# A change to a kernel

A Trainium2 kernel in raw Bass. Each change is traced through the code before it is run; then its result is given, and at the end why.

## The inputs

From the reference program:

~~~python
kernel_name = 'mk_dlrm_tower_d1_rec_r8_5defe3'
~~~

The reference program's inputs, by name, type and shape:

~~~text
r_bottom_output: float32 [512, 128]
ids: int32 [512, 26]
tbl_0: float32 [125000, 128]
tbl_1: float32 [12500, 128]
tbl_2: float32 [1000, 128]
tbl_3: float32 [12500, 128]
tbl_4: float32 [12500, 128]
tbl_5: float32 [1000, 128]
tbl_6: float32 [12500, 128]
tbl_7: float32 [12500, 128]
tbl_8: float32 [1250, 128]
tbl_9: float32 [1000, 128]
tbl_10: float32 [12500, 128]
tbl_11: float32 [1000, 128]
tbl_12: float32 [1250, 128]
tbl_13: float32 [1000, 128]
tbl_14: float32 [1250, 128]
tbl_15: float32 [12500, 128]
tbl_16: float32 [1250, 128]
tbl_17: float32 [12500, 128]
tbl_18: float32 [1000, 128]
tbl_19: float32 [1250, 128]
tbl_20: float32 [1000, 128]
tbl_21: float32 [1250, 128]
tbl_22: float32 [1000, 128]
tbl_23: float32 [1000, 128]
tbl_24: float32 [1250, 128]
tbl_25: float32 [1250, 128]
W_top1: float32 [479, 512]
b_top1: float32 [512]
W_top2: float32 [512, 256]
b_top2: float32 [256]
W_top3: float32 [256, 1]
~~~

## The kernel

This version passes the check below.

~~~python
from contextlib import ExitStack
import concourse.bass as bass
from concourse import mybir
FP32 = mybir.dt.float32
ALU = mybir.AluOpType
ACT = mybir.ActivationFunctionType
def dlrm_program(nc, bottom, ids, tables, W1, b1, W2, b2, W3, y_out):
    P = 128
    B, D = bottom.shape
    TABLES = len(tables)
    F = TABLES + 1
    TILES = B // P
    FS = 32
    GS = P // FS
    GROUPS = P // GS
    H1, H2 = W2.shape
    N1, N2 = H1 // P, H2 // P
    TU = 4
    xunits = [list(range(f, min(f + TU, F))) for f in range(0, F, TU)]
    NX = len(xunits)
    XA = [u for u in range(NX) if u % 2 == 0]
    XV = [u for u in range(NX) if u % 2 == 1]
    GB = 4
    GU = 2 * GB
    NG = GROUPS // GU
    CH = 3
    rows = [F - 1 - CH * m for m in range(F // CH)]
    first_row = [sum(rows[:m]) for m in range(len(rows))]
    KZ = sum(rows)
    ctx = ExitStack()
    with ctx:
        def sb(name, shape, dt=FP32):
            return ctx.enter_context(nc.sbuf_tensor(name, shape, dt))
        def pb(name, shape):
            return ctx.enter_context(nc.psum_tensor(name, shape, FP32))
        def sem(name):
            return ctx.enter_context(nc.semaphore(name))
        idx = sb("idx", [P, TILES, TABLES], mybir.dt.int32)
        feat = sb("feat", [P, TILES, F, D])
        featT = sb("featT", [D, B, FS])
        bottomT = sb("bottomT", [D, B])
        ident = sb("ident", [P, P])
        z = sb("z", [F, 2, F, P])
        zT = sb("zT", [P, 2, CH, P])
        w1z = sb("w1z", [P, CH, H1])
        w1b = sb("w1b", [D, H1])
        w2 = sb("w2", [P, N1, H2])
        w3 = sb("w3", [P, N2])
        b1c = sb("b1c", [P, N1])
        b2c = sb("b2c", [P, N2])
        h1 = sb("h1", [P, N1, P])
        h2 = sb("h2", [P, N2, P])
        y = sb("y", [1, B])
        psX = [pb(f"psX{i}", [P, TU, P]) for i in range(2)]
        psG = [pb(f"psG{i}", [P, 2, 512]) for i in range(2)]
        psL = [pb(f"psL{i}", [P, 4, P]) for i in range(2)]
        idx_in = sem("idx_in")
        bottom_in = sem("bottom_in")
        rows_in = [[sem(f"rows_in_{t}_{u}") for u in range(NX)] for t in range(TILES)]
        w1_zeroed = sem("w1_zeroed")
        weights_in = sem("weights_in")
        ident_zeroed = sem("ident_zeroed")
        ident_made = sem("ident_made")
        pads_zeroed = sem("pads_zeroed")
        xposed = sem("xposed")
        xcopied_a = sem("xcopied_a")
        xcopied_v = sem("xcopied_v")
        gram_done = sem("gram_done")
        zcopied_a = sem("zcopied_a")
        zcopied_v = sem("zcopied_v")
        packed = [sem(f"packed_{i}") for i in range(2)]
        l1_done = sem("l1_done")
        h1_a = sem("h1_a")
        h1_v = sem("h1_v")
        l2_done = sem("l2_done")
        h2_a = sem("h2_a")
        h2_v = sem("h2_v")
        l3_done = sem("l3_done")
        y_made = sem("y_made")
        y_out_done = sem("y_out_done")
        block = ctx.enter_context(nc.Block())
        PACKS = len(rows)
        def gram_block(n, s):
            v = psG[n % 2][FS * s:FS * s + F, :, 0:GB * GS * F]
            return v.rearrange("i k (g s j) -> i s j k g", g=GB, s=GS)[:, s]
        def z_block(t, n, s):
            b0 = GS * GU * (n % NG)
            v = z[:, t % 2, :, b0:b0 + GS * GU].rearrange("i j (k g s) -> i s j k g", k=2, s=GS)
            return v[:, s]
        @block.sync
        def _(sp):
            sp.dma_start(idx[:], ids.rearrange("(t p) f -> p t f", p=P)).then_inc(idx_in, 16)
            sp.dma_start(feat[:, :, 0, :], bottom.rearrange("(t p) d -> p t d", p=P)).then_inc(bottom_in, 16)
            sp.dma_start(w1b[:], W1[W1.shape[0] - D:, :]).then_inc(weights_in, 16)
            sp.dma_start(w2[:], W2.rearrange("(k p) n -> p k n", p=P)).then_inc(weights_in, 16)
            with nc.allow_non_contiguous_dma(reason="a bias or a weight column over partitions"):
                sp.dma_start(w3[:], W3.rearrange("(k p) o -> p (k o)", p=P)).then_inc(weights_in, 16)
                sp.dma_start(b1c[:], b1.rearrange("(k p) -> p k", p=P)).then_inc(weights_in, 16)
                sp.dma_start(b2c[:], b2.rearrange("(k p) -> p k", p=P)).then_inc(weights_in, 16)
            sp.wait_ge(w1_zeroed, 1)
            start = 0
            for i in range(F - 1):
                n = F - 1 - i
                p0 = first_row[i // CH] + rows[i // CH] - n
                sp.dma_start(w1z[p0:p0 + n, i % CH, :], W1[start:start + n, :]).then_inc(weights_in, 16)
                start += n
            for t in range(TILES):
                sp.wait_ge(zcopied_a, 2 * NG * (t + 1))
                sp.wait_ge(zcopied_v, 2 * NG * (t + 1))
                if t >= 2:
                    sp.wait_ge(l1_done, t - 1)
                for m in range(PACKS):
                    sp.dma_start(zT[first_row[m]:first_row[m] + rows[m], t % 2, :, :],
                                 z[CH * m + 1:F, t % 2, CH * m:CH * m + CH, :]).then_inc(packed[t % 2], 16)
            sp.wait_ge(y_made, TILES)
            sp.dma_start(y_out.rearrange("b o -> o b"), y[0:1, :]).then_inc(y_out_done, 16)
            sp.wait_ge(y_out_done, 16)
        @block.gpsimd
        def _(pool):
            nc.gpsimd.memset(ident[:], 0.0).then_inc(ident_zeroed, 1)
            pool.wait_ge(ident_zeroed, 1)
            nc.gpsimd.affine_select(out=ident[:], in_=ident[:], compare_op=ALU.not_equal, fill=1.0, base=0,
                                    pattern=[[-1, P]], channel_multiplier=1).then_inc(ident_made, 1)
            pool.wait_ge(idx_in, 16)
            for t in range(TILES):
                for u, unit in enumerate(xunits):
                    for f in unit:
                        if f:
                            nc.gpsimd.indirect_dma_start(
                                feat[:, t, f, :], None, tables[f - 1],
                                bass.IndirectOffsetOnAxis(idx[:, t, f - 1:f], 0)).then_inc(rows_in[t][u], 16)
        @block.tensor
        def _(pe):
            pe.wait_ge(ident_made, 1)
            pe.wait_ge(bottom_in, 16)
            for t in range(TILES):
                for u, unit in enumerate(xunits):
                    n = NX * t + u
                    pe.wait_ge(rows_in[t][u], 16 * sum(f > 0 for f in unit))
                    if n >= 2:
                        before = (n - 2) % NX
                        done, mine = (xcopied_a, XA) if before in XA else (xcopied_v, XV)
                        pe.wait_ge(done, len(mine) * ((n - 2) // NX) + mine.index(before) + 1)
                    for k, f in enumerate(unit):
                        last = nc.tensor.transpose(psX[n % 2][:, k, :], feat[:, t, f, :], ident[:])
                    last.then_inc(xposed, 1)
                pe.wait_ge(xcopied_a, len(XA) * (t + 1))
                pe.wait_ge(xcopied_v, len(XV) * (t + 1))
                if t == 0:
                    pe.wait_ge(pads_zeroed, 1)
                for v in range(NG):
                    n = NG * t + v
                    if n >= 2:
                        pe.wait_ge(zcopied_a, 2 * (n - 1))
                        pe.wait_ge(zcopied_v, 2 * (n - 1))
                    for g in range(GU):
                        out = psG[n % 2][:, g // GB, (g % GB) * GS * F:(g % GB + 1) * GS * F]
                        b0 = P * t + GS * (GU * v + g)
                        last = nc.tensor.matmul(out, featT[:, b0:b0 + GS, :].rearrange("d s f -> d (s f)"),
                                                featT[:, b0:b0 + GS, 0:F], start=True, stop=True)
                    last.then_inc(gram_done, 1)
                if t == 0:
                    pe.wait_ge(weights_in, 16 * (5 + F - 1))
                if t >= 1:
                    pe.wait_ge(h2_a, t)
                    pe.wait_ge(y_made, t)
                pe.wait_ge(packed[t % 2], 16 * PACKS * (t // 2 + 1))
                for o in range(N1):
                    for c in range(CH):
                        nc.tensor.matmul(psL[o // 2][:, o % 2, :], w1z[0:KZ, c, P * o:P * (o + 1)], zT[0:KZ, t % 2, c, :],
                                         start=(c == 0), stop=False)
                    last = nc.tensor.matmul(psL[o // 2][:, o % 2, :], w1b[:, P * o:P * (o + 1)],
                                            bottomT[:, P * t:P * (t + 1)], start=False, stop=True)
                last.then_inc(l1_done, 1)
                pe.wait_ge(h1_a, 2 * (t + 1))
                pe.wait_ge(h1_v, 2 * (t + 1))
                for o in range(N2):
                    for c in range(N1):
                        last = nc.tensor.matmul(psL[o][:, 2, :], w2[:, c, P * o:P * (o + 1)],
                                                h1[:, c, :], start=(c == 0), stop=(c == N1 - 1))
                last.then_inc(l2_done, 1)
                pe.wait_ge(h2_a, t + 1)
                pe.wait_ge(h2_v, t + 1)
                for c in range(N2):
                    last = nc.tensor.matmul(psL[1][0:1, 3, :], w3[:, c:c + 1], h2[:, c, :],
                                            start=(c == 0), stop=(c == N2 - 1))
                last.then_inc(l3_done, 1)
        def featT_slots(t, unit):
            return featT[:, P * t:P * (t + 1), unit[0]:unit[-1] + 1]
        @block.scalar
        def _(act):
            for t in range(TILES):
                for u in XA:
                    n = NX * t + u
                    act.wait_ge(xposed, n + 1)
                    k = len(xunits[u])
                    if u == 0:
                        nc.scalar.activation(bottomT[:, P * t:P * (t + 1)], psX[n % 2][:, 0, :], ACT.Copy)
                    nc.scalar.activation(featT_slots(t, xunits[u]),
                                         psX[n % 2][:, 0:k, :].rearrange("d f b -> d b f"),
                                         ACT.Copy).then_inc(xcopied_a, 1)
                for v in range(NG):
                    n = NG * t + v
                    act.wait_ge(gram_done, n + 1)
                    if v == 0 and t >= 2:
                        act.wait_ge(packed[t % 2], 16 * PACKS * (t // 2))
                    for s in (0, 1):
                        nc.scalar.activation(z_block(t, n, s), gram_block(n, s), ACT.Copy).then_inc(zcopied_a, 1)
                act.wait_ge(l1_done, t + 1)
                if t == 0:
                    act.wait_ge(weights_in, 16 * (5 + F - 1))
                for o in (0, 1):
                    nc.scalar.activation(h1[:, o, :], psL[o // 2][:, o % 2, :], ACT.Relu, bias=b1c[:, o:o + 1]).then_inc(h1_a, 1)
                act.wait_ge(l2_done, t + 1)
                nc.scalar.activation(h2[:, 0, :], psL[0][:, 2, :], ACT.Relu, bias=b2c[:, 0:1]).then_inc(h2_a, 1)
        @block.vector
        def _(dve):
            nc.vector.memset(w1z[:], 0.0).then_inc(w1_zeroed, 1)
            nc.vector.memset(featT[:, :, F:FS], 0.0).then_inc(pads_zeroed, 1)
            for t in range(TILES):
                for u in XV:
                    n = NX * t + u
                    dve.wait_ge(xposed, n + 1)
                    k = len(xunits[u])
                    nc.vector.tensor_copy(featT_slots(t, xunits[u]),
                                          psX[n % 2][:, 0:k, :].rearrange("d f b -> d b f")).then_inc(xcopied_v, 1)
                for v in range(NG):
                    n = NG * t + v
                    dve.wait_ge(gram_done, n + 1)
                    if v == 0 and t >= 2:
                        dve.wait_ge(packed[t % 2], 16 * PACKS * (t // 2))
                    for s in (2, 3):
                        nc.vector.tensor_copy(z_block(t, n, s), gram_block(n, s)).then_inc(zcopied_v, 1)
                dve.wait_ge(l1_done, t + 1)
                if t == 0:
                    dve.wait_ge(weights_in, 16 * (5 + F - 1))
                for o in (2, 3):
                    nc.vector.tensor_scalar(h1[:, o, :], psL[o // 2][:, o % 2, :], b1c[:, o:o + 1], 0.0,
                                            ALU.add, ALU.max).then_inc(h1_v, 1)
                dve.wait_ge(l2_done, t + 1)
                nc.vector.tensor_scalar(h2[:, 1, :], psL[1][:, 2, :], b2c[:, 1:2], 0.0,
                                        ALU.add, ALU.max).then_inc(h2_v, 1)
                dve.wait_ge(l3_done, t + 1)
                nc.vector.tensor_copy(y[0:1, P * t:P * (t + 1)], psL[1][0:1, 3, :]).then_inc(y_made, 1)
def kernel(**inputs):
    import numpy as _np
    import concourse.bacc as _bacc
    from concourse import mybir as _mybir
    from concourse.bass_utils import run_bass_kernel_spmd as _run
    nc = _bacc.Bacc("TRN2", target_bir_lowering=False, num_devices=1)
    table_names = [f"tbl_{i}" for i in range(26)]
    arrays, args = {}, {}
    for name in ["r_bottom_output", "ids", *table_names, "W_top1", "b_top1", "W_top2", "b_top2", "W_top3"]:
        a = _np.ascontiguousarray(inputs[name])
        arrays[f"in_{name}"] = a
        args[name] = nc.dram_tensor(f"in_{name}", a.shape, _mybir.dt.from_np(a.dtype), kind="ExternalInput").ap()
    y = nc.dram_tensor("out_y", (inputs["ids"].shape[0], 1), _mybir.dt.float32, kind="ExternalOutput").ap()
    dlrm_program(nc, args["r_bottom_output"], args["ids"], [args[n] for n in table_names], args["W_top1"],
                 args["b_top1"], args["W_top2"], args["b_top2"], args["W_top3"], y)
    r = _run(nc, [arrays], core_ids=[0])
    return r.results[0]["out_y"]
~~~

## The check

Each version is built for the chip and then run in the instruction-level simulator with its race detector on. The run must end, and the outputs must be finite and agree with the reference within bounds. A version can fail by a data race, a semaphore race, a deadlock, NaN or inf, wrong values, a read of memory that it has not written, or a refusal by the build. The simulator fills memory that was never written with NaN and refuses most reads of bytes that still belong to an earlier tile. The race detector takes semaphore waits and drains, with what follows from them, as order. Queue order serves between TensorE's matmuls and transposes, except in the row-tile case below; on another engine it does not order a compute instruction's write after an earlier compute instruction's read, whatever the distance. It also counts as data races, when nothing orders them, two engines on one PSUM bank and 32-partition quadrant, reads included; two matmuls from different row tiles of one tiling mode into one bank and quadrant; and two Pool instructions in which different Q7 cores both read or both write the same 16 partitions, the cores being counted from each operand's start partition. A wait on an engine's compute instruction covers its earlier compute instructions. Most reads of SBUF or PSUM bytes last written under another tensor's name are refused, padding included.

## Change 1, to the kernel above

~~~diff
--- before.py
+++ after.py
@@ -2,6 +2,8 @@
 import concourse.bass as bass
 from concourse import mybir
 FP32 = mybir.dt.float32
+FP32R = mybir.dt.float32r
+INT32 = mybir.dt.int32
 ALU = mybir.AluOpType
 ACT = mybir.ActivationFunctionType
 def dlrm_program(nc, bottom, ids, tables, W1, b1, W2, b2, W3, y_out):
@@ -15,18 +17,72 @@
     GROUPS = P // GS
     H1, H2 = W2.shape
     N1, N2 = H1 // P, H2 // P
+    NR = 8
+    small = [f for f in range(1, F) if tables[f - 1].shape[0] <= NR * P]
+    Q = tables[small[0] - 1].shape[0] // NR
+    assert all(tables[f - 1].shape[0] == NR * Q for f in small)
+    BY_ACT = [2 if j % 2 else 1 for j in range(len(small))]
+    slots = [1, 2, 3, 0] + list(range(4, F))
+    slot_of = {f: s for s, f in enumerate(slots)}
+    LATE = 3
+    gathered = [f for f in range(F) if f not in small]
+    xunits = [[0, 4, 5], [7, 8], [9, 11, 13], [15, 16, 17], [18, 20, 22], [25, 26], [1, 2]]
+    assert sorted(sum(xunits, [])) == gathered
+    NX = len(xunits)
     TU = 4
-    xunits = [list(range(f, min(f + TU, F))) for f in range(0, F, TU)]
-    NX = len(xunits)
-    XA = [u for u in range(NX) if u % 2 == 0]
-    XV = [u for u in range(NX) if u % 2 == 1]
+    order = [f for unit in xunits for f in unit]
+    place = {f: k for k, f in enumerate(order)}
     GB = 4
     GU = 2 * GB
     NG = GROUPS // GU
+    gunits = [(t, GU * v, GU, 0, F) for t in range(TILES - 1) for v in range(NG)]
+    gunits += [(TILES - 1, GU * v, GU, LATE, F) for v in range(NG)]
+    gunits += [(TILES - 1, 0, GROUPS, 0, LATE)]
     CH = 3
     rows = [F - 1 - CH * m for m in range(F // CH)]
     first_row = [sum(rows[:m]) for m in range(len(rows))]
     KZ = sum(rows)
+    PACKS = len(rows)
+    def w1_row(f, g):
+        return f * (F - 1) - f * (f - 1) // 2 + g - f - 1
+    def w1_pieces():
+        pieces = []
+        for i in range(F - 1):
+            p0 = first_row[i // CH] - (CH * (i // CH) + 1)
+            for j in range(i + 1, F):
+                r = w1_row(min(slots[i], slots[j]), max(slots[i], slots[j]))
+                last = pieces[-1] if pieces else None
+                if last and last[2] == i % CH and last[3] + last[1] == p0 + j and last[0] + last[1] == r:
+                    pieces[-1] = (last[0], last[1] + 1, last[2], last[3])
+                else:
+                    pieces.append((r, 1, i % CH, p0 + j))
+        return pieces
+    W1P = w1_pieces()
+    WEIGHTS = 5 + len(W1P)
+    plan = [("ids", 0), ("ids", 1)]
+    for j in range(len(small)):
+        plan.append(("small", j))
+        if j + 2 < len(small):
+            plan.append(("ids", j + 2))
+        if j >= 4:
+            plan += [("xpose", 0, u) for u in range(2 * (j - 4), min(2 * (j - 3), NX))]
+    plan += [("gram", 0)] + [("xpose", 1, u) for u in range(NX)] + [("layers", 0)]
+    for t in range(1, TILES - 1):
+        plan += [("gram", t)]
+        if t + 1 < TILES - 1:
+            plan += [("xpose", t + 1, u) for u in range(NX)]
+        plan += [("layers", t)]
+    last = TILES - 1
+    plan = [x for x in plan if x != ("layers", last - 1)]
+    plan += [("xpose", last, u) for u in range(NX - 1)] + [("gram", last), ("layers", last - 1),
+             ("xpose", last, NX - 1), ("gram late", last), ("layers", last)]
+    xsteps = [x for x in plan if x[0] in ("ids", "small", "xpose")]
+    def copier(x):
+        return "dve" if x[0] == "xpose" and x[2] % 2 else "act"
+    def copies_by(engine, x):
+        return sum(copier(y) == engine for y in xsteps[:xsteps.index(x) + 1])
+    def fills(x):
+        return sum(y[0] != "small" for y in xsteps[:xsteps.index(x) + 1])
     ctx = ExitStack()
     with ctx:
         def sb(name, shape, dt=FP32):
@@ -35,11 +91,22 @@
             return ctx.enter_context(nc.psum_tensor(name, shape, FP32))
         def sem(name):
             return ctx.enter_context(nc.semaphore(name))
-        idx = sb("idx", [P, TILES, TABLES], mybir.dt.int32)
-        feat = sb("feat", [P, TILES, F, D])
+        idx = sb("idx", [P, TILES, TABLES], INT32)
+        ids_r = sb("ids_r", [P, TILES, TABLES], FP32R)
+        ident = sb("ident", [P, P])
+        ident_r = sb("ident_r", [P, P], FP32R)
+        row_int = sb("row_int", [P, NR], INT32)
+        row = sb("row", [P, NR])
+        minus_row = sb("minus_row", [P, NR])
+        feat = sb("feat", [P, 2, len(order), D])
+        whole = sb("whole", [Q, 2, NR, D])
+        hi = sb("hi", [Q, 2, NR, D], FP32R)
+        lo = sb("lo", [Q, 2, NR, D], FP32R)
+        ids_all = sb("ids_all", [P, 2, B])
+        distance = sb("distance", [P, B])
+        onehot = sb("onehot", [P, NR, B], FP32R)
         featT = sb("featT", [D, B, FS])
         bottomT = sb("bottomT", [D, B])
-        ident = sb("ident", [P, P])
         z = sb("z", [F, 2, F, P])
         zT = sb("zT", [P, 2, CH, P])
         w1z = sb("w1z", [P, CH, H1])
@@ -55,14 +122,24 @@
         psG = [pb(f"psG{i}", [P, 2, 512]) for i in range(2)]
         psL = [pb(f"psL{i}", [P, 4, P]) for i in range(2)]
         idx_in = sem("idx_in")
-        bottom_in = sem("bottom_in")
+        bottom_in = [sem(f"bottom_in_{i}") for i in range(2)]
         rows_in = [[sem(f"rows_in_{t}_{u}") for u in range(NX)] for t in range(TILES)]
+        whole_in = [sem(f"whole_in_{i}") for i in range(2)]
         w1_zeroed = sem("w1_zeroed")
         weights_in = sem("weights_in")
         ident_zeroed = sem("ident_zeroed")
         ident_made = sem("ident_made")
+        row_numbered = sem("row_numbered")
+        row_made = sem("row_made")
+        ids_r_made = sem("ids_r_made")
         pads_zeroed = sem("pads_zeroed")
-        xposed = sem("xposed")
+        hi_made = sem("hi_made")
+        lo_made = sem("lo_made")
+        distance_made = sem("distance_made")
+        onehot_a = sem("onehot_a")
+        onehot_v = sem("onehot_v")
+        onehot_used = sem("onehot_used")
+        xfilled = sem("xfilled")
         xcopied_a = sem("xcopied_a")
         xcopied_v = sem("xcopied_v")
         gram_done = sem("gram_done")
@@ -78,99 +155,165 @@
         l3_done = sem("l3_done")
         y_made = sem("y_made")
         y_out_done = sem("y_out_done")
+        xcopied = {"act": xcopied_a, "dve": xcopied_v}
         block = ctx.enter_context(nc.Block())
-        PACKS = len(rows)
         def gram_block(n, s):
-            v = psG[n % 2][FS * s:FS * s + F, :, 0:GB * GS * F]
-            return v.rearrange("i k (g s j) -> i s j k g", g=GB, s=GS)[:, s]
-        def z_block(t, n, s):
-            b0 = GS * GU * (n % NG)
-            v = z[:, t % 2, :, b0:b0 + GS * GU].rearrange("i j (k g s) -> i s j k g", k=2, s=GS)
-            return v[:, s]
+            _, _, products, j0, j1 = gunits[n]
+            part = psG[n % 2][FS * s:FS * s + F]
+            if products == GU:
+                v = part[:, :, 0:GB * GS * (j1 - j0)]
+                return v.rearrange("i k (g s j) -> i s j k g", g=GB, s=GS)[:, s]
+            v = part[:, 0, 0:products * GS * (j1 - j0)]
+            return v.rearrange("i (g s j) -> i s j g", g=products, s=GS)[:, s]
+        def z_block(n, s):
+            t, g0, products, j0, j1 = gunits[n]
+            v = z[:, t % 2, j0:j1, GS * g0:GS * (g0 + products)]
+            if products == GU:
+                return v.rearrange("i j (k g s) -> i s j k g", k=2, s=GS)[:, s]
+            return v.rearrange("i j (g s) -> i s j g", s=GS)[:, s]
+        def units_of(t, late):
+            return [n for n, g in enumerate(gunits) if g[0] == t and (g[2] != GU) == late]
+        def featT_slots(t, unit):
+            s = [slot_of[f] for f in unit]
+            step = s[1] - s[0]
+            assert s == list(range(s[0], s[-1] + 1, step))
+            return featT[:, P * t:P * (t + 1), s[0]:s[-1] + 1:step]
         @block.sync
         def _(sp):
+            def load_whole(j):
+                if j >= 2:
+                    sp.wait_ge(lo_made, j - 1)
+                sp.dma_start(whole[:, j % 2], tables[small[j] - 1].rearrange("(q r) d -> q r d", r=NR)
+                             ).then_inc(whole_in[j % 2], 16)
+            def load_bottom(t):
+                if t >= 2:
+                    sp.wait_ge(xfilled, fills(("xpose", t - 2, 0)))
+                sp.dma_start(feat[:, t % 2, place[0]], bottom[P * t:P * (t + 1), :]).then_inc(bottom_in[t % 2], 16)
             sp.dma_start(idx[:], ids.rearrange("(t p) f -> p t f", p=P)).then_inc(idx_in, 16)
-            sp.dma_start(feat[:, :, 0, :], bottom.rearrange("(t p) d -> p t d", p=P)).then_inc(bottom_in, 16)
+            load_whole(0)
+            load_whole(1)
+            load_bottom(0)
+            load_bottom(1)
+            sp.wait_ge(w1_zeroed, 1)
+            share = -(-len(W1P) // (len(small) - 2))
+            for j in range(2, len(small)):
+                load_whole(j)
+                for r, n, c, p in W1P[share * (j - 2):share * (j - 1)]:
+                    sp.dma_start(w1z[p:p + n, c, :], W1[r:r + n, :]).then_inc(weights_in, 16)
             sp.dma_start(w1b[:], W1[W1.shape[0] - D:, :]).then_inc(weights_in, 16)
             sp.dma_start(w2[:], W2.rearrange("(k p) n -> p k n", p=P)).then_inc(weights_in, 16)
             with nc.allow_non_contiguous_dma(reason="a bias or a weight column over partitions"):
                 sp.dma_start(w3[:], W3.rearrange("(k p) o -> p (k o)", p=P)).then_inc(weights_in, 16)
                 sp.dma_start(b1c[:], b1.rearrange("(k p) -> p k", p=P)).then_inc(weights_in, 16)
                 sp.dma_start(b2c[:], b2.rearrange("(k p) -> p k", p=P)).then_inc(weights_in, 16)
-            sp.wait_ge(w1_zeroed, 1)
-            start = 0
-            for i in range(F - 1):
-                n = F - 1 - i
-                p0 = first_row[i // CH] + rows[i // CH] - n
-                sp.dma_start(w1z[p0:p0 + n, i % CH, :], W1[start:start + n, :]).then_inc(weights_in, 16)
-                start += n
+            def pack(t, m):
+                sp.dma_start(zT[first_row[m]:first_row[m] + rows[m], t % 2, :, :],
+                             z[CH * m + 1:F, t % 2, CH * m:CH * m + CH, :]).then_inc(packed[t % 2], 16)
             for t in range(TILES):
-                sp.wait_ge(zcopied_a, 2 * NG * (t + 1))
-                sp.wait_ge(zcopied_v, 2 * NG * (t + 1))
+                if t + 2 < TILES:
+                    load_bottom(t + 2)
+                sp.wait_ge(zcopied_a, 2 * (units_of(t, False)[-1] + 1))
+                sp.wait_ge(zcopied_v, 2 * (units_of(t, False)[-1] + 1))
                 if t >= 2:
                     sp.wait_ge(l1_done, t - 1)
                 for m in range(PACKS):
-                    sp.dma_start(zT[first_row[m]:first_row[m] + rows[m], t % 2, :, :],
-                                 z[CH * m + 1:F, t % 2, CH * m:CH * m + CH, :]).then_inc(packed[t % 2], 16)
+                    if (t, m) != (TILES - 1, 0):
+                        pack(t, m)
+            sp.wait_ge(zcopied_a, 2 * len(gunits))
+            sp.wait_ge(zcopied_v, 2 * len(gunits))
+            pack(TILES - 1, 0)
             sp.wait_ge(y_made, TILES)
             sp.dma_start(y_out.rearrange("b o -> o b"), y[0:1, :]).then_inc(y_out_done, 16)
             sp.wait_ge(y_out_done, 16)
         @block.gpsimd
         def _(pool):
             nc.gpsimd.memset(ident[:], 0.0).then_inc(ident_zeroed, 1)
+            nc.gpsimd.iota(row_int[:], pattern=[[1, NR]], base=0, channel_multiplier=NR).then_inc(row_numbered, 1)
             pool.wait_ge(ident_zeroed, 1)
             nc.gpsimd.affine_select(out=ident[:], in_=ident[:], compare_op=ALU.not_equal, fill=1.0, base=0,
                                     pattern=[[-1, P]], channel_multiplier=1).then_inc(ident_made, 1)
             pool.wait_ge(idx_in, 16)
             for t in range(TILES):
                 for u, unit in enumerate(xunits):
+                    if t >= 2:
+                        pool.wait_ge(xfilled, fills(("xpose", t - 2, u)))
                     for f in unit:
                         if f:
                             nc.gpsimd.indirect_dma_start(
-                                feat[:, t, f, :], None, tables[f - 1],
+                                feat[:, t % 2, place[f], :], None, tables[f - 1],
                                 bass.IndirectOffsetOnAxis(idx[:, t, f - 1:f], 0)).then_inc(rows_in[t][u], 16)
         @block.tensor
         def _(pe):
-            pe.wait_ge(ident_made, 1)
-            pe.wait_ge(bottom_in, 16)
-            for t in range(TILES):
-                for u, unit in enumerate(xunits):
-                    n = NX * t + u
-                    pe.wait_ge(rows_in[t][u], 16 * sum(f > 0 for f in unit))
-                    if n >= 2:
-                        before = (n - 2) % NX
-                        done, mine = (xcopied_a, XA) if before in XA else (xcopied_v, XV)
-                        pe.wait_ge(done, len(mine) * ((n - 2) // NX) + mine.index(before) + 1)
-                    for k, f in enumerate(unit):
-                        last = nc.tensor.transpose(psX[n % 2][:, k, :], feat[:, t, f, :], ident[:])
-                    last.then_inc(xposed, 1)
-                pe.wait_ge(xcopied_a, len(XA) * (t + 1))
-                pe.wait_ge(xcopied_v, len(XV) * (t + 1))
+            def x_free(n):
+                if n >= 2:
+                    before = xsteps[n - 2]
+                    pe.wait_ge(xcopied[copier(before)], copies_by(copier(before), before))
+            def spread_ids(n, j):
+                x_free(n)
+                for t in range(TILES):
+                    last = nc.tensor.matmul(psX[n % 2][:, t, :],
+                                            ids_r[:, t, small[j] - 1:small[j]].to_broadcast([P, P]),
+                                            ident_r[:], start=True, stop=True)
+                last.then_inc(xfilled, 1)
+            def look_up(n, j):
+                x_free(n)
+                pe.wait_ge(hi_made, j + 1)
+                pe.wait_ge(lo_made, j + 1)
+                by_dve = NR - BY_ACT[j]
+                for r in range(NR):
+                    if r < by_dve:
+                        pe.wait_ge(onehot_v, NR * j - sum(BY_ACT[:j]) + r + 1)
+                    else:
+                        pe.wait_ge(onehot_a, sum(BY_ACT[:j]) + r - by_dve + 1)
+                    nc.tensor.matmul(psX[n % 2][:].rearrange("d t b -> d (t b)"), hi[:, j % 2, r, :],
+                                     onehot[0:Q, r, :], start=(r == 0), stop=False)
+                    last = nc.tensor.matmul(psX[n % 2][:].rearrange("d t b -> d (t b)"), lo[:, j % 2, r, :],
+                                            onehot[0:Q, r, :], start=False, stop=(r == NR - 1))
+                    last.then_inc(onehot_used, 1)
+            def transpose(n, t, u):
+                x_free(n)
+                if u == 0:
+                    pe.wait_ge(bottom_in[t % 2], 16 * (t // 2 + 1))
+                pe.wait_ge(rows_in[t][u], 16 * sum(f > 0 for f in xunits[u]))
+                for k, f in enumerate(xunits[u]):
+                    last = nc.tensor.transpose(psX[n % 2][:, k, :], feat[:, t % 2, place[f], :], ident[:])
+                last.then_inc(xfilled, 1)
+            def gram(t, late):
+                newest = ("xpose", t, NX - 2 if t == TILES - 1 and not late else NX - 1)
+                pe.wait_ge(xcopied_a, copies_by("act", newest))
+                pe.wait_ge(xcopied_v, copies_by("dve", newest))
                 if t == 0:
-                    pe.wait_ge(pads_zeroed, 1)
-                for v in range(NG):
-                    n = NG * t + v
+                    pe.wait_ge(xcopied_a, copies_by("act", ("small", len(small) - 1)))
+                    pe.wait_ge(pads_zeroed, 2)
+                for n in units_of(t, late):
+                    _, g0, products, j0, j1 = gunits[n]
                     if n >= 2:
                         pe.wait_ge(zcopied_a, 2 * (n - 1))
                         pe.wait_ge(zcopied_v, 2 * (n - 1))
-                    for g in range(GU):
-                        out = psG[n % 2][:, g // GB, (g % GB) * GS * F:(g % GB + 1) * GS * F]
-                        b0 = P * t + GS * (GU * v + g)
+                    w = GS * (j1 - j0)
+                    for g in range(products):
+                        if products == GU:
+                            out = psG[n % 2][:, g // GB, (g % GB) * w:(g % GB + 1) * w]
+                        else:
+                            out = psG[n % 2][:, 0, g * w:(g + 1) * w]
+                        b0 = P * t + GS * (g0 + g)
                         last = nc.tensor.matmul(out, featT[:, b0:b0 + GS, :].rearrange("d s f -> d (s f)"),
-                                                featT[:, b0:b0 + GS, 0:F], start=True, stop=True)
+                                                featT[:, b0:b0 + GS, j0:j1], start=True, stop=True)
                     last.then_inc(gram_done, 1)
+            def layers(t):
                 if t == 0:
-                    pe.wait_ge(weights_in, 16 * (5 + F - 1))
+                    pe.wait_ge(weights_in, 16 * WEIGHTS)
                 if t >= 1:
                     pe.wait_ge(h2_a, t)
                     pe.wait_ge(y_made, t)
                 pe.wait_ge(packed[t % 2], 16 * PACKS * (t // 2 + 1))
                 for o in range(N1):
+                    out = psL[o // 2][:, o % 2, :]
                     for c in range(CH):
-                        nc.tensor.matmul(psL[o // 2][:, o % 2, :], w1z[0:KZ, c, P * o:P * (o + 1)], zT[0:KZ, t % 2, c, :],
+                        nc.tensor.matmul(out, w1z[0:KZ, c, P * o:P * (o + 1)], zT[0:KZ, t % 2, c, :],
                                          start=(c == 0), stop=False)
-                    last = nc.tensor.matmul(psL[o // 2][:, o % 2, :], w1b[:, P * o:P * (o + 1)],
-                                            bottomT[:, P * t:P * (t + 1)], start=False, stop=True)
+                    last = nc.tensor.matmul(out, w1b[:, P * o:P * (o + 1)], bottomT[:, P * t:P * (t + 1)],
+                                            start=False, stop=True)
                 last.then_inc(l1_done, 1)
                 pe.wait_ge(h1_a, 2 * (t + 1))
                 pe.wait_ge(h1_v, 2 * (t + 1))
@@ -185,63 +328,156 @@
                     last = nc.tensor.matmul(psL[1][0:1, 3, :], w3[:, c:c + 1], h2[:, c, :],
                                             start=(c == 0), stop=(c == N2 - 1))
                 last.then_inc(l3_done, 1)
-        def featT_slots(t, unit):
-            return featT[:, P * t:P * (t + 1), unit[0]:unit[-1] + 1]
+            pe.wait_ge(ident_made, 1)
+            pe.wait_ge(ids_r_made, 2)
+            for kind, *at in plan:
+                if kind == "ids":
+                    spread_ids(xsteps.index((kind, *at)), *at)
+                elif kind == "small":
+                    look_up(xsteps.index((kind, *at)), *at)
+                elif kind == "xpose":
+                    transpose(xsteps.index((kind, *at)), *at)
+                elif kind == "layers":
+                    layers(*at)
+                else:
+                    gram(*at, kind == "gram late")
+        def copy_rows(eng_copy, t, u):
+            k = len(xunits[u])
+            n = xsteps.index(("xpose", t, u))
+            return eng_copy(featT_slots(t, xunits[u]), psX[n % 2][:, 0:k, :].rearrange("d f b -> d b f"))
         @block.scalar
         def _(act):
-            for t in range(TILES):
-                for u in XA:
-                    n = NX * t + u
-                    act.wait_ge(xposed, n + 1)
-                    k = len(xunits[u])
-                    if u == 0:
-                        nc.scalar.activation(bottomT[:, P * t:P * (t + 1)], psX[n % 2][:, 0, :], ACT.Copy)
-                    nc.scalar.activation(featT_slots(t, xunits[u]),
-                                         psX[n % 2][:, 0:k, :].rearrange("d f b -> d b f"),
-                                         ACT.Copy).then_inc(xcopied_a, 1)
-                for v in range(NG):
-                    n = NG * t + v
+            def split_high(j):
+                act.wait_ge(whole_in[j % 2], 16 * (j // 2 + 1))
+                if j >= 2:
+                    act.wait_ge(onehot_used, NR * (j - 1))
+                nc.scalar.activation(hi[:, j % 2], whole[:, j % 2], ACT.Copy).then_inc(hi_made, 1)
+            def copy_ids(j):
+                if j >= 2:
+                    act.wait_ge(onehot_v, NR * (j - 1) - sum(BY_ACT[:j - 1]))
+                    act.wait_ge(distance_made, sum(BY_ACT[:j - 1]))
+                n = xsteps.index(("ids", j))
+                act.wait_ge(xfilled, fills(("ids", j)))
+                nc.scalar.activation(ids_all[:, j % 2], psX[n % 2][:].rearrange("p t b -> p (t b)"),
+                                     ACT.Copy).then_inc(xcopied_a, 1)
+            def make_onehot(j):
+                act.wait_ge(xcopied_a, copies_by("act", ("ids", j)))
+                for i in range(BY_ACT[j]):
+                    r = NR - BY_ACT[j] + i
+                    made = sum(BY_ACT[:j]) + i
+                    if made:
+                        act.wait_ge(onehot_a, made)
+                    nc.scalar.activation(distance[:], ids_all[:, j % 2], ACT.Abs,
+                                         bias=minus_row[:, r:r + 1]).then_inc(distance_made, 1)
+                    act.wait_ge(distance_made, made + 1)
+                    if j >= 1:
+                        act.wait_ge(onehot_used, NR * (j - 1) + r + 1)
+                    nc.scalar.activation(onehot[:, r, :], distance[:], ACT.Relu, bias=1.0,
+                                         scale=-1.0).then_inc(onehot_a, 1)
+            def copy_looked_up(j):
+                n = xsteps.index(("small", j))
+                act.wait_ge(onehot_used, NR * (j + 1))
+                nc.scalar.activation(featT[:, :, slot_of[small[j]]], psX[n % 2][:].rearrange("d t b -> d (t b)"),
+                                     ACT.Copy).then_inc(xcopied_a, 1)
+            def copy_transposed(t, u):
+                n = xsteps.index(("xpose", t, u))
+                act.wait_ge(xfilled, fills(("xpose", t, u)))
+                if u == 0:
+                    nc.scalar.activation(bottomT[:, P * t:P * (t + 1)], psX[n % 2][:, 0, :], ACT.Copy)
+                copy_rows(lambda out, in_: nc.scalar.activation(out, in_, ACT.Copy), t, u).then_inc(xcopied_a, 1)
+            def copy_gram(t, late):
+                if t >= 2 and not late:
+                    act.wait_ge(packed[t % 2], 16 * PACKS * (t // 2))
+                for n in units_of(t, late):
                     act.wait_ge(gram_done, n + 1)
-                    if v == 0 and t >= 2:
-                        act.wait_ge(packed[t % 2], 16 * PACKS * (t // 2))
                     for s in (0, 1):
-                        nc.scalar.activation(z_block(t, n, s), gram_block(n, s), ACT.Copy).then_inc(zcopied_a, 1)
+                        nc.scalar.activation(z_block(n, s), gram_block(n, s), ACT.Copy).then_inc(zcopied_a, 1)
+            def layers(t):
+                if t == 0:
+                    act.wait_ge(weights_in, 16 * WEIGHTS)
                 act.wait_ge(l1_done, t + 1)
-                if t == 0:
-                    act.wait_ge(weights_in, 16 * (5 + F - 1))
                 for o in (0, 1):
-                    nc.scalar.activation(h1[:, o, :], psL[o // 2][:, o % 2, :], ACT.Relu, bias=b1c[:, o:o + 1]).then_inc(h1_a, 1)
+                    nc.scalar.activation(h1[:, o, :], psL[0][:, o, :], ACT.Relu, bias=b1c[:, o:o + 1]).then_inc(h1_a, 1)
                 act.wait_ge(l2_done, t + 1)
                 nc.scalar.activation(h2[:, 0, :], psL[0][:, 2, :], ACT.Relu, bias=b2c[:, 0:1]).then_inc(h2_a, 1)
+            split_high(0)
+            act.wait_ge(row_made, 2)
+            for kind, *at in plan:
+                if kind == "ids":
+                    copy_ids(*at)
+                elif kind == "small":
+                    make_onehot(*at)
+                    if at[0] + 1 < len(small):
+                        split_high(at[0] + 1)
+                    copy_looked_up(*at)
+                elif kind == "xpose":
+                    if copier((kind, *at)) == "act":
+                        copy_transposed(*at)
+                elif kind == "layers":
+                    layers(*at)
+                else:
+                    copy_gram(*at, kind == "gram late")
         @block.vector
         def _(dve):
-            nc.vector.memset(w1z[:], 0.0).then_inc(w1_zeroed, 1)
-            nc.vector.memset(featT[:, :, F:FS], 0.0).then_inc(pads_zeroed, 1)
-            for t in range(TILES):
-                for u in XV:
-                    n = NX * t + u
-                    dve.wait_ge(xposed, n + 1)
-                    k = len(xunits[u])
-                    nc.vector.tensor_copy(featT_slots(t, xunits[u]),
-                                          psX[n % 2][:, 0:k, :].rearrange("d f b -> d b f")).then_inc(xcopied_v, 1)
-                for v in range(NG):
-                    n = NG * t + v
+            def split_low(j):
+                dve.wait_ge(hi_made, j + 1)
+                if j >= 2:
+                    dve.wait_ge(onehot_used, NR * (j - 1))
+                nc.vector.tensor_tensor(lo[:, j % 2], whole[:, j % 2], hi[:, j % 2], ALU.subtract).then_inc(lo_made, 1)
+            def make_onehot(j):
+                dve.wait_ge(xcopied_a, copies_by("act", ("ids", j)))
+                for r in range(NR - BY_ACT[j]):
+                    if j >= 1:
+                        dve.wait_ge(onehot_used, NR * (j - 1) + r + 1)
+                    nc.vector.tensor_scalar(onehot[:, r, :], ids_all[:, j % 2], row[:, r:r + 1], None,
+                                            ALU.is_equal).then_inc(onehot_v, 1)
+            def copy_transposed(t, u):
+                dve.wait_ge(xfilled, fills(("xpose", t, u)))
+                copy_rows(nc.vector.tensor_copy, t, u).then_inc(xcopied_v, 1)
+            def copy_gram(t, late):
+                if t >= 2 and not late:
+                    dve.wait_ge(packed[t % 2], 16 * PACKS * (t // 2))
+                for n in units_of(t, late):
                     dve.wait_ge(gram_done, n + 1)
-                    if v == 0 and t >= 2:
-                        dve.wait_ge(packed[t % 2], 16 * PACKS * (t // 2))
                     for s in (2, 3):
-                        nc.vector.tensor_copy(z_block(t, n, s), gram_block(n, s)).then_inc(zcopied_v, 1)
+                        nc.vector.tensor_copy(z_block(n, s), gram_block(n, s)).then_inc(zcopied_v, 1)
+            def layers(t):
+                if t == 0:
+                    dve.wait_ge(weights_in, 16 * WEIGHTS)
                 dve.wait_ge(l1_done, t + 1)
-                if t == 0:
-                    dve.wait_ge(weights_in, 16 * (5 + F - 1))
                 for o in (2, 3):
-                    nc.vector.tensor_scalar(h1[:, o, :], psL[o // 2][:, o % 2, :], b1c[:, o:o + 1], 0.0,
+                    nc.vector.tensor_scalar(h1[:, o, :], psL[1][:, o - 2, :], b1c[:, o:o + 1], 0.0,
                                             ALU.add, ALU.max).then_inc(h1_v, 1)
                 dve.wait_ge(l2_done, t + 1)
                 nc.vector.tensor_scalar(h2[:, 1, :], psL[1][:, 2, :], b2c[:, 1:2], 0.0,
                                         ALU.add, ALU.max).then_inc(h2_v, 1)
                 dve.wait_ge(l3_done, t + 1)
                 nc.vector.tensor_copy(y[0:1, P * t:P * (t + 1)], psL[1][0:1, 3, :]).then_inc(y_made, 1)
+            nc.vector.memset(w1z[:], 0.0).then_inc(w1_zeroed, 1)
+            dve.wait_ge(row_numbered, 1)
+            nc.vector.tensor_copy(row[:], row_int[:]).then_inc(row_made, 1)
+            dve.wait_ge(row_made, 1)
+            nc.vector.tensor_scalar(minus_row[:], row[:], -1.0, None, ALU.mult).then_inc(row_made, 1)
+            dve.wait_ge(ident_made, 1)
+            nc.vector.tensor_copy(ident_r[:], ident[:]).then_inc(ids_r_made, 1)
+            dve.wait_ge(idx_in, 16)
+            nc.vector.tensor_copy(ids_r[:], idx[:]).then_inc(ids_r_made, 1)
+            split_low(0)
+            for kind, *at in plan:
+                if kind == "small":
+                    make_onehot(*at)
+                    if at[0] + 1 < len(small):
+                        split_low(at[0] + 1)
+                    if at[0] == 0:
+                        nc.vector.memset(featT[:, :, F:FS], 0.0).then_inc(pads_zeroed, 1)
+                        nc.vector.memset(featT[:, P * (TILES - 1):B, 0:len(xunits[-1])], 0.0).then_inc(pads_zeroed, 1)
+                elif kind == "xpose":
+                    if copier((kind, *at)) == "dve":
+                        copy_transposed(*at)
+                elif kind == "layers":
+                    layers(*at)
+                elif kind in ("gram", "gram late"):
+                    copy_gram(*at, kind == "gram late")
 def kernel(**inputs):
     import numpy as _np
     import concourse.bacc as _bacc
~~~

### Trace

1. The diff in order.
- Constants: `small` = [3,6,10,12,14,19,21,23,24], `slots`, seven `xunits`, `gunits`, `w1_pieces`, and `plan`/`xsteps` with `copier`, `copies_by`, `fills`.
- SBUF: `ids_r`, `ident_r`, `row*`, two-deep `feat`, `whole`, `hi`, `lo`, `ids_all`, `distance`, `onehot`. PSUM is unchanged: psX 2 banks, psG 4, psL 2.
- Semaphores: `bottom_in` and `whole_in` in pairs; new `row_*`, `ids_r_made`, `hi_made`, `lo_made`, `distance_made`, `onehot_*`, and `xfilled`.
- `gram_block` and `z_block` gain a late form; `featT_slots` is strided.
- sync: table loads, per-tile bottom loads, weights in pieces, the last pack held back. gpsimd: `iota`, gathers with waits.
- tensor, scalar, vector: all follow `plan`.

2. Sizes. The shapes fit F=27, B=512, D=128, TILES=4, with H1=512 and H2=256. Per partition: featT 65536, z 27648, feat 2·18·512=18432, onehot 16384, whole+hi+lo 24576, ids_all 4096, distance 2048, w1z 6144, w2 4096, and about 14 KB for the rest. That is near 183 KB against about 208 KiB usable. KZ = 26+23+...+2 = 126.

3. Weight permutation. `slots` puts f1,f2,f3,f0 in slots 0..3. For i=0 the pairs are (1,2),(1,3), then (0,1), then (1,4..26): 3 pieces. i=1 gives 3, i=2 gives 2, and i=3..25 give one each: 31 in all. share = ceil(31/7) = 5, so seven slices cover 35. WEIGHTS = 36, matching 31+5 increments of 16. The destination `p0 + j` = first_row[m] − (3m+1) + j is the partition where `pack` puts z row j, and c = i%3 agrees.

4. Plan. xsteps: ids0, ids1, small0, ids2, small1, ... small4(10), ids6(11), x00(12), x01(13), small5(14), ids7, x02, x03, small6, ids8, x04, x05, small7, x06(23), small8(24), x1 25..31, x2 32..38, x3 39..45. Every engine walks this order. Can `x_free` hang? small5 needs x00 copied, which ACT does before its small5 step. ids7 needs x01, which DVE does after `split_low(5)`, and that waits on `hi_made` 6, issued in ACT's small4 step. x30 (39) needs x25. No cycle appears.

5. psX hazards. Each bank is rewritten only after step n−2's copier incremented its counter. For u==0 the bottomT copy precedes the counted copy on ACT, and a wait on the later instruction covers it. The four spread matmuls each start fresh in one bank; per the Trainium skill's page on PSUM, `first_mm` clears bits and not data, so earlier quarters stay. The look-up starts once over the whole bank and adds 15 times; nothing interleaves on that bank.

6. Look-up values. iota gives row[q,r]=8q+r, and `whole` is "(q r) d", so id = 8q+r selects whole[q,r]. The broadcast ids column against the identity gives ids[n] on every partition; small ids lie below 1024. ACT's form is Relu(1−|id−row|): 1 at equality, 0 elsewhere. hi plus the residual lo restores the fp32 value. Both matmul operands are FP32R, written by converting instructions.

7. onehot counts. BY_ACT = 1,2,1,2,...; at j=0 DVE makes rows 0..6 and ACT row 7; at j=1 DVE makes 0..5 and ACT 6,7. PE at j=1, r=0 waits onehot_v ≥ 8−1+0+1 = 8: correct after seven. At r=6 it waits onehot_a ≥ 1+0+1 = 2: correct. Does row 6 changing writers race? The new writer waits `onehot_used` 8(j−1)+7, an increment that follows PE's wait on the old writer. At j=8, r=7 ACT waits 64, and the total at that point is 64.

8. ids_all and distance. copy_ids(2) waits onehot_v ≥ 7 and distance_made ≥ 1, all readers of j=0. Could ACT overwrite distance before its own Relu read it? `act.wait_ge(onehot_a, made)` stands before each Abs but the first, and `distance_made` made+1 before each Relu. ACT reads minus_row after row_made 2.

9. whole, hi, lo. Load j waits lo_made j−1, and lo(j−2) itself waited for hi(j−2), so both readers are finished. hi(j) waits onehot_used 8(j−1), the end of look-up j−2, which had waited on lo_made and so on DVE's read of hi. `whole_in` is shared only by loads thus serialised.

10. feat. Tile 2 gathers wait on fills(x0u), bottom(2) on fills(x00); bottom_in[0] goes 16 then 32, the second issued after PE passed the first. Bottom(3) is issued at SP t=1, before those packs, and needs x10, filled before layers 0. Progress holds.

11. Grams. Tiles 0..2 use n 0..11, early tile 3 uses 12..15 with w=4·24=96 (384 columns), late n=16 has 32 products of 12 columns, 384 again. n=16 waits zcopied ≥ 30, covering unit 14. ACT reads quadrants 0,1 and DVE 2,3, as the bank rule requires.

12. Early tile 3 reads all 32 slots as stationary while f1,f2 are missing. Who wrote slots 0,1? The memset of featT[:, 384:512, 0:2], second pads_zeroed increment, waited as 2 by PE at t=0. Slot 2 is f3, copied for all tiles at small0. Packs m≥1 use rows ≥4, untouched by the zeros. The late copy into slots 0,1 waits xfilled of x36, issued after gram 3's matmuls, so the write follows those reads.

13. z and zT. Early copies of tile 3 wait packed[1] ≥ 144. The late unit writes columns 0..2; packs m≥1 of tile 3 read columns ≥3, so they are disjoint. pack(3,0) waits 34 on both counters. Tile 3 packs wait l1_done 2, that is layers 1. packed[1] reaches 288 with nine packs. layers(2) needs packed[0] 288, issued by SP at t=2 from zcopied 24 and l1_done 1, both reached before it. The tail does not cycle.

14. Remaining. DVE's row→minus_row is waited through row_made 1, and ident_r and ids_r through ids_r_made 2. Pool's iota touches no PSUM and no shared buffer. psL waits on h2_a and y_made are kept, and bottomT is covered by gram's xcopied_a wait.

15. Weighing. No access was left unordered and no count was off. The riskiest new access is the late overwrite of featT slots 0,1 after early reads, closed by `act.wait_ge(xfilled, fills(("xpose", t, u)))`. Residual doubt lies in builder rules for FP32R operands and the 1.0 bias, on which the Trainium skill does not say enough. The forecast is a pass.

Verdict before the run: it passes the check (chance of passing: 83 in 100).

### Result

The version passed the check.

## Why change 1 passed

A near version read memory that it had not written, or went out of bounds:

~~~text
RuntimeError: Attempt to read data for sbuf tensor featT (id: 20) accessed memory that's partially uninitialized
~~~

From that version to this one:

~~~diff
--- before.py
+++ after.py
@@ -284,4 +284,5 @@
                 pe.wait_ge(xcopied_v, copies_by("dve", newest))
                 if t == 0:
+                    pe.wait_ge(xcopied_a, copies_by("act", ("small", len(small) - 1)))
                     pe.wait_ge(pads_zeroed, 2)
                 for n in units_of(t, late):
~~~

The weakest place is the first gram. The plan ends tile 0 with `("small", 7)`, `("xpose", 0, 6)`, `("small", 8)`, `("gram", 0)`, at xsteps 22, 23 and 24 for the first three.

In `gram(0, False)`, `newest` is `("xpose", 0, 6)`. ACT has made 21 copies by then (24 steps less three DVE ones), so that wait asks `xcopied_a` for 21. The copy of small table 8, feature 24 into featT slot 24, is ACT's 22nd. PE has issued the look-up before it, but nothing else on PE waits for ACT to evacuate the bank before the first gram's first matmuls: `x_free` would ask for it only at step 26.

`pe.wait_ge(xcopied_a, copies_by("act", ("small", len(small) - 1)))` asks for 22. The near version lacks exactly that line, and its message names featT as partially uninitialized; slot 24 is the only region of tile 0 left open, since the wait for 21 covers all earlier small copies and ACT's transposed copies, `xcopied_v` covers DVE's three, and `pads_zeroed` covers slots 27 to 31.

The rule comes from the code and the check: a cumulative wait covers only copies up to its count, and a gram's matmul may not read unwritten memory. Grams of later tiles wait for later ACT copies, so they cover the 22nd. The original kernel had no small copies; its gram waited for every unit of the tile.

The trace in hindsight. The outcome was right, but the deciding wait was never examined. Steps 11 and 12 treat the grams without the last look-up. Step 12 stops at "Slot 2 is f3, copied for all tiles at small0" and never asks about feature 24 at step 24, after `("xpose", 0, 6)`.

Step 4, "Every engine walks this order": only tensor, scalar and vector iterate over `plan`; sync and gpsimd run their own loops.

Step 14, "no shared buffer": iota writes `row_int`, which DVE reads after `dve.wait_ge(row_numbered, 1)`.

Step 7, "the total at that point is 64": 64 is the least it must be. Rows 0 to 6 of look-up 8 may already have added up to seven, which does no harm to a wait for 64.

The other recounted figures hold: 31 pieces, WEIGHTS 36, 384 columns, zcopied 30 and 34, packed 288. The pass settles the doubts of step 15 about FP32R operands and the 1.0 bias for this build and the simulator; no run on the chip is shown.

To carry over. When a change interleaves several kinds of producer on one cumulative semaphore, list the steps after the one a consumer waits for and check that each slot it reads has its own copy within the awaited count, or another write that a wait covers.
